# Two transformer layers: windowed, latent and relative attention with expert feed-forward blocks

A Trainium2 kernel in raw Bass, and a series of changes to it. Each change is traced through the code, then its result is given.

The kernel is written engine by engine: each engine runs its own program with a loop `Fori(0, B)` over the batch, and only semaphores order the engines against each other. Three attentions ("win", "mla", "rel") split queries and keys into three bf16 parts, store them to DRAM scratch and load them back as stacked rows of `q_stack` and `k_stack`, so that one 128-row matmul sums the part products. Rows 112 and 113 of `q_stack` carry the negated maximum for "win" and "mla" against key rows of 1.0, while rows 64 to 111 are used only by "rel" and are zeroed in `k_stack` again at the end of each iteration. SP loads `q_stack` and ACT loads `k_stack`; the tensor engine waits for `s_stk` and `s_stkk` before it forms scores. DVE takes maxima, splits and normalises, ACT does the exponentials, and Pool computes powers.

## The inputs

The reference program's inputs, by name, type and shape:

~~~text
L0_attn_x: float32 [16, 512, 128]
L0_attn_Wq: float32 [128, 128]
L0_attn_bq: float32 [128]
L0_attn_Wk: float32 [128, 128]
L0_attn_bk: float32 [128]
L0_attn_Wv: float32 [128, 128]
L0_attn_bv: float32 [128]
L0_attn_Wo: float32 [128, 128]
L0_attn_bo: float32 [128]
L0_ffn_g1: float32 [128]
L0_ffn_Wq: float32 [128, 128]
L0_ffn_Wdkv: float32 [128, 64]
L0_ffn_Wuk: float32 [64, 128]
L0_ffn_Wuv: float32 [64, 128]
L0_ffn_Wo: float32 [128, 128]
L0_ffn_g2: float32 [128]
L0_ffn_gate_w: float32 [128, 8]
L0_ffn_w1: float32 [8, 128, 256]
L0_ffn_w2: float32 [8, 256, 128]
L1_attn_Wq: float32 [128, 128]
L1_attn_bq: float32 [128]
L1_attn_Wk: float32 [128, 128]
L1_attn_bk: float32 [128]
L1_attn_Wv: float32 [128, 128]
L1_attn_bv: float32 [128]
L1_attn_Wo: float32 [128, 128]
L1_attn_bo: float32 [128]
L1_attn_rel_emb: float32 [511, 8]
L1_ffn_centroid: float32 [8, 128]
L1_ffn_Wg: float32 [8, 128, 342]
L1_ffn_bg: float32 [8, 342]
L1_ffn_W1: float32 [8, 128, 342]
L1_ffn_b1: float32 [8, 342]
L1_ffn_W2: float32 [8, 342, 128]
L1_ffn_b2: float32 [8, 128]
~~~

## The kernel

This version passes the check below. Parts that the changes do not touch are left out, as marked.

~~~python
from contextlib import ExitStack
import concourse.bass as bass
from concourse import mybir
F32 = mybir.dt.float32
BF16 = mybir.dt.bfloat16
ALU = mybir.AluOpType
ACT = mybir.ActivationFunctionType
AX = mybir.AxisListType
def two_layers(nc, dram):
    B, T, D = dram["L0_attn_x"].shape
    H, DH = 16, 8
    HT = H // 2
    LB = 32
    P = 128
    NT = T // P
    E = dram["L0_ffn_gate_w"].shape[1]
    F0 = dram["L0_ffn_w1"].shape[2]
    F1 = dram["L1_ffn_Wg"].shape[2]
    C0 = F0 // P
    C1 = 3
    CW = F1 // C1
    LAT = dram["L0_ffn_Wdkv"].shape[1]
    WIN = 32
    WQ = P + WIN
    SCALE = float(DH) ** -0.5
    LOW = -1e30
    NREL = dram["L1_attn_rel_emb"].shape[0]
    QP = 3 * T + 1
    VW = 16
    SHIFT = 112
    NCONST = 28
    MLA_MAX = [(j, h0, n, n // 2) for half in (0, HT) for j, n in ((0, 8), (1, 4), (2, 2), (3, 2))
               for h0 in range(half, half + HT, n)]
    WIN_MAX = [(j, h0) for half in (0, HT) for j in range(NT) for h0 in range(half, half + HT, 4)]
    NS = NT * (P // LB) * 2
    NSQ = NS // NT
    ctx = ExitStack()
    with ctx:
        def sb(name, shape, dt=F32):
            return ctx.enter_context(nc.sbuf_tensor(name, shape, dt))
        def sem(name):
            return ctx.enter_context(nc.semaphore(name))
        names = ["L0_attn_Wq", "L0_attn_Wk", "L0_attn_Wv", "L0_attn_Wo", "L0_ffn_Wq", "L0_ffn_Wo",
                 "L1_attn_Wq", "L1_attn_Wk", "L1_attn_Wv", "L1_attn_Wo"]
        W = {n: sb("w_" + n, [P, D]) for n in names}
# ... lines 46 to 77 left out
        q_stack = sb("q_stack", [P, H, T], BF16)
        k_stack = sb("k_stack", [P, H, T], BF16)
        probs = sb("probs", [P, 2 * 4 * 1280])
        v0 = sb("v0", [P, NT, H, VW])
# ... lines 82 to 102 left out
        wt_full = sb("wt_full", [E, T])
        wt_mid = sb("wt_mid", [E, T], BF16)
        negmax = sb("negmax", [P, 2, 4 * HT, NT])
        cpart = sb("cpart", [NT * HT, 2, 2, P], BF16)
        rden = sb("rden", [P, NT, H])
        top = sb("top", [P, 8, NT, E])
        tc = sb("tc", [P, 8, NT])
        wparts = sb("wparts", [P, T], BF16)
        wt_f = c_t[0:E, :]
        mcol = sb("mcol", [P, 2, HT * LB])
        cm = sb("cm", [P, 2])
        pause = sb("pause", [P, 1])
        crow = sb("crow", [P, P], BF16)
        crow_mid = sb("crow_mid", [2, P])
        hid_a = probs[:, 0:3 * T].rearrange("p (n t) -> p n t", n=3)
        hid_b = probs[:, 3 * T:6 * T].rearrange("p (n t) -> p n t", n=3)
        hid_c = probs[:, 6 * T:9 * T].rearrange("p (n t) -> p n t", n=3)
        y_t = probs[:, 9 * T:10 * T]
        PS = ctx.enter_context(nc.psum_tensor("ps", [P, 8, 512], F32))
        scr = {(a, n): nc.dram_tensor(f"scr_{a}_{n}", [3 * DH, H, T], BF16, kind="Internal").ap()
               for a, names in (("win", ("q", "k")), ("mla", ("q", "k")), ("rel", ("qe", "qo", "k")))
               for n in names}
        zrow_d = nc.dram_tensor("zrow_d", [2, H * T], BF16, kind="Internal").ap()
        rel_d = nc.dram_tensor("rel_d", [3, DH, 1024], BF16, kind="Internal").ap()
        ATT = ("win", "mla", "rel")
# ... lines 128 to 139 left out
        s_xr = sem("xr_done")
        s_tr = sem("xn_transposed")
        s_xnt = sem("xn_t_copied")
        s_proj = {a: sem("qk_projected_" + a) for a in ATT}
        s_vproj = {a: sem("v_projected_" + a) for a in ATT}
        s_lat = sem("latent_projected")
        s_ct = sem("c_t_copied")
        s_qkf = {a: sem("qk_copied_" + a) for a in ATT}
        s_parts = {a: sem("parts_split_" + a) for a in ATT}
        s_v = {a: sem("v_copied_" + a) for a in ATT}
        s_scr = {a: sem("parts_stored_" + a) for a in ATT}
        s_stk = {a: sem("q_stack_loaded_" + a) for a in ATT}
        s_zero = sem("upper_key_rows_cleared")
        s_stkk = {a: sem("k_stack_loaded_" + a) for a in ATT}
        s_sc = {a: sem("scores_for_max_" + a) for a in ("win", "mla")}
        s_mx = {a: sem("max_taken_" + a) for a in ("win", "mla")}
        s_mxt = {a: sem("max_transposed_" + a) for a in ("win", "mla")}
        s_cp = {a: sem("max_split_" + a) for a in ("win", "mla")}
        s_sh = {(a, n): sem(f"shift_rows_{n}_loaded_{a}") for a in ("win", "mla") for n in range(2)}
        s_st = {a: sem("scores_t_" + a) for a in ("win", "mla")}
        s_ex = {a: sem("probs_ready_" + a) for a in ATT}
        s_pv = {a: sem("pv_done_" + a) for a in ATT}
        s_or = {a: sem("o_raw_copied_" + a) for a in ATT}
        s_ort = {a: sem("o_raw_transposed_" + a) for a in ATT}
        s_on = {a: sem("o_normalised_" + a) for a in ATT}
# ... lines 165 to 189 left out
        s_x2 = sem("x2_done")
        s_out = sem("zero_rows_and_out_stored")
        s_rs = sem("rel_scores")
        s_rm = sem("rel_max_over_key_tiles")
# ... lines 194 to 196 left out
        s_rcs = sem("rel_max_split")
        s_rsh = sem("rel_scores_shifted")
        s_link2 = sem("rel_vector_chain")
        block = ctx.enter_context(nc.Block())
        col_loads = [(col[n][:], dram[n].rearrange("(p o) -> p o", o=1)) for n in cols]
        loads = [(W[n][:], dram[n]) for n in names] + [
# ... lines 203 to 206 left out
            (wu[:], dram["L1_ffn_W1"].rearrange("e c f -> c e f")),
            (bv0[:], dram["L0_attn_bv"].rearrange("(o d) -> o d", o=1).to_broadcast([P, D])),
            (bv1[:], dram["L1_attn_bv"].rearrange("(o d) -> o d", o=1).to_broadcast([P, D])),
            (tmp[:].rearrange("p a b -> p (a b)"),
             dram["L1_ffn_centroid"].rearrange("(o e) d -> o (e d)", o=1)[:, 0:4 * D].to_broadcast([P, 4 * D])),
            (x1[:].rearrange("p a b -> p (a b)"),
             dram["L1_ffn_centroid"].rearrange("(o e) d -> o (e d)", o=1)[:, 4 * D:8 * D].to_broadcast([P, 4 * D])),
        ] + col_loads
        for e in range(E):
            loads.append((w2[:, e, :, :], dram["L0_ffn_w2"][e].rearrange("(c p) d -> p c d", p=P)))
            loads.append((wd[:, e, :, :], dram["L1_ffn_W2"][e].rearrange("(c p) d -> p c d", p=CW)))
        bias_loads = [(bg[:], dram["L1_ffn_bg"]),
                      (bu[:], dram["L1_ffn_b1"])]
        NLOAD = 16 * (len(loads) + 2)
        SCR = {"win": 16 * 6, "mla": 16 * 6, "rel": 16 * 9}
        QST = {"win": 16 * 4, "mla": 16 * 4, "rel": 16 * 7}
        KST = {"win": 16 * 3, "mla": 16 * 3, "rel": 16 * 6}
        @block.sync
        def _(sp):
            rel_t = dram["rel_emb_t"]
            tail = NREL - 256
            relx = probs[0:DH, 0:1024]
            sp.dma_start(relx[:, 0:256], rel_t[:, tail:NREL]).then_inc(s_relx, 16)
            sp.dma_start(relx[:, 256:256 + NREL], rel_t).then_inc(s_relx, 16)
            with nc.allow_non_contiguous_dma(reason="one row repeated, and short biases"):
                for dst, src in bias_loads:
                    sp.dma_start(dst.rearrange("p e c -> p (e c)"), src).then_inc(s_load, 16)
                for dst, src in loads:
                    sp.dma_start(dst, src).then_inc(s_load, 16)
            sp.wait_ge(s_vset, 1)
            sp.dma_start(zrow_d.rearrange("a (b c) -> (a b) c", c=P), wparts[:, 0:P]).then_inc(s_out, 16)
            sp.wait_ge(s_vset, 2)
            sp.wait_ge(s_out, 16)
            sp.dma_start(k_stack[64:SHIFT].rearrange("p h t -> p (h t)"),
                         zrow_d[0:1].to_broadcast([SHIFT - 64, H * T])).then_inc(s_zero, 16)
            for p in range(3):
                sp.dma_start(rel_d[p], k_stack[0:DH, 2 * p:2 * p + 2, :].rearrange("p a b -> p (a b)"))\
                  .then_inc(s_rel_sp, 16)
            sp.wait_ge(s_rel_sp, 48)
            for n in range(2):
                for s, p in enumerate((0, 1, 2, 0, 1, 0)):
                    sp.dma_start(rel_stack[64 * n + DH * s:64 * n + DH * s + DH, n:2 * T],
                                 rel_d[p][:, 0:2 * T - n]).then_inc(s_rel_ld, 16)
            sp.wait_ge(s_load, NLOAD)
            sp.wait_ge(s_vset, 3)
            sp.wait_ge(s_out, 16)
            with sp.Fori(0, B) as i:
                def store_parts(a):
                    sp.wait_ge(s_parts[a], i * 2 + 2)
                    for p in range(3):
                        if a == "rel":
                            parts = (("qe", q_parts[:, p * T:p * T + T]),
                                     ("qo", q_parts[:, 3 * T + p * T:3 * T + p * T + T]))
                        else:
                            parts = (("q", q_plain[:, p, :]),)
                        for n, src in parts + (("k", k_parts[:, p, :]),):
                            dst = scr[a, n][DH * p:DH * p + DH].rearrange("d h t -> h d t")
                            sp.dma_start(dst, src).then_inc(s_scr[a], 16)
                def load_q_stack(a):
                    sp.wait_ge(s_scr[a], i * SCR[a] + SCR[a])
                    sp.dma_start(q_stack[SHIFT:SHIFT + 2].rearrange("p h t -> p (h t)"), zrow_d)\
                      .then_inc(s_stk[a], 16)
                    for n, name in enumerate(("qe", "qo") if a == "rel" else ("q",)):
                        for s, m, p in ((0, 3, 0), (3, 2, 1), (5, 1, 2)):
                            r = 64 * n + DH * s
                            src = scr[a, name][DH * p:DH * p + DH].rearrange("(o d) h t -> o d (h t)", o=1)
                            sp.dma_start(q_stack[r:r + DH * m], src.to_broadcast([m, DH, H * T]))\
                              .then_inc(s_stk[a], 16)
                def load_shift(a, half):
                    sp.wait_ge(s_cp[a], i * 2 + half + 1)
                    for p in range(2):
                        dst = q_stack[SHIFT + p:SHIFT + p + 1, half * HT:half * HT + HT]\
                            .rearrange("o h (j q) -> o (h j) q", j=NT)
                        sp.dma_start(dst, cpart[:, half, p, :]).then_inc(s_sh[a, half], 16)
                sp.dma_start(x[:], dram["L0_attn_x"][i].rearrange("(j p) d -> p j d", p=P)).then_inc(s_x, 16)
                store_parts("win")
                load_q_stack("win")
                store_parts("mla")
                load_shift("win", 0)
                load_shift("win", 1)
                sp.wait_ge(s_pv["win"], i * 4 + 4)
                load_q_stack("mla")
                load_shift("mla", 0)
                load_shift("mla", 1)
                store_parts("rel")
                sp.wait_ge(s_pv["mla"], i * 4 + 4)
                load_q_stack("rel")
                sp.wait_ge(s_rsh, i * NS + NS)
                sp.dma_start(k_stack[64:SHIFT].rearrange("p h t -> p (h t)"),
                             zrow_d[0:1].to_broadcast([SHIFT - 64, H * T])).then_inc(s_zero, 16)
                sp.wait_ge(s_x2, i + 1)
                sp.dma_start(dram["out"][i].rearrange("(j p) d -> p j d", p=P), x1[:]).then_inc(s_out, 16)
            sp.wait_ge(s_out, 16 * B + 16)
        @block.gpsimd
        def _(pool):
            made = [0]
            def done(ins):
                made[0] += 1
                ins.then_inc(s_const, 1)
            def after():
                pool.wait_ge(s_const, made[0])
            done(pool.memset(ident[:], 0.0))
            done(pool.memset(causal_qk[:], 0.0))
            done(pool.memset(causal_kq[:], 0.0))
            done(pool.memset(band_qk[:], 0.0))
            done(pool.memset(band_kq[:], 0.0))
            done(pool.memset(sel_w[:], 0.0))
            done(pool.memset(sel_c[:], 0.0))
            done(pool.memset(power[:, 0, :], 0.5))
            done(pool.memset(power[:, 1, :], -0.5))
            for e in range(E):
                done(pool.memset(rev[:, :, e:e + 1], float(E - e)))
            after()
            def keep(t, op, fill, base, pattern, mult):
                done(pool.affine_select(out=t, in_=t, compare_op=op, fill=fill, base=base,
                                        pattern=pattern, channel_multiplier=mult))
            keep(ident[:], ALU.not_equal, 1.0, 0, [[-1, P]], 1)
            keep(causal_qk[:], ALU.is_ge, LOW, 0, [[-1, P]], 1)
            keep(causal_kq[:], ALU.is_ge, LOW, 0, [[1, P]], -1)
            keep(band_qk[:], ALU.is_ge, LOW, WIN, [[-1, WQ]], 1)
            keep(band_kq[:], ALU.is_ge, LOW, 0, [[1, WQ]], -1)
            for n in range(3):
                keep(sel_w[:], ALU.not_equal, 1.0, -32 * n, [[-1, E], [0, P]], 1)
                after()
            for n in range(2):
                keep(sel_c[:], ALU.not_equal, 1.0, -32 * n, [[-1, 2], [0, P]], 1)
                after()
            keep(band_qk[:], ALU.is_ge, LOW, WIN - 1 - WIN, [[1, WQ]], -1)
            keep(band_kq[:], ALU.is_ge, LOW, WIN - 1, [[-1, WQ]], 1)
            with pool.Fori(0, B) as i:
                def power_of(n):
                    pool.wait_ge(s_gs, i * 5 + n + 1)
                    if n == 4:
                        nc.gpsimd.tensor_tensor(top[:, 0], top[:, 7],
                                                power[:, 0, :].rearrange("p (j e) -> p j e", e=E),
                                                ALU.pow).then_inc(s_pow, 1)
                    else:
                        nc.gpsimd.tensor_tensor(rstd[:], rvar[:], power[:, 1, 0:NT], ALU.pow).then_inc(s_pow, 1)
                power_of(0)
                power_of(1)
                power_of(2)
                power_of(3)
                power_of(4)
        @block.scalar
        def _(act):
            def ident_of(out, in_, bias=0.0, scale=1.0):
                return nc.scalar.activation(out, in_, ACT.Identity, bias=bias, scale=scale)
            act.wait_ge(s_load, NLOAD)
            act.wait_ge(s_vset, 3)
            with act.Fori(0, B) as i:
                def copy_qk(a, qbank, kbank, bq, bks):
                    if a != "win":
                        act.wait_ge(s_parts[{"mla": "win", "rel": "mla"}[a]], i * 2 + 2)
                    act.wait_ge(s_proj[a], i * 2 + 1)
                    ident_of(q_f[:], PS[:, qbank, :], bias=bq).then_inc(s_qkf[a], 1)
                    act.wait_ge(s_proj[a], i * 2 + 2)
                    ident_of(k_f[:], PS[:, kbank, :], bias=bks, scale=SCALE).then_inc(s_qkf[a], 1)
                def load_k_stack(a):
                    act.wait_ge(s_scr[a], i * SCR[a] + SCR[a])
                    for n in range(2 if a == "rel" else 1):
                        for s, m in ((0, 3), (3, 2), (5, 1)):
                            r = 64 * n + DH * s
                            act.dma_start(k_stack[r:r + DH * m], scr[a, "k"][0:DH * m]).then_inc(s_stkk[a], 16)
                act.wait_ge(s_tr, i * 3 + 1)
                ident_of(xn_t[:], PS[:, 0, :]).then_inc(s_xnt, 1)
                act.wait_ge(s_tr, i * 3 + 2)
                ident_of(h_t[:], PS[:, 1, :], scale=col["L0_ffn_g1"][:, 0:1]).then_inc(s_xnt, 1)
                act.wait_ge(s_lat, i + 1)
                ident_of(c_t[:], PS[0:LAT, 6, :]).then_inc(s_ct, 1)
                copy_qk("win", 2, 3, col["L0_attn_bq"][:, 0:1], bk0s[:, 0:1])
                copy_qk("mla", 5, 7, 0.0, 0.0)
                load_k_stack("win")
                for n in range(H // 2):
                    if n >= 4 and n % 2 == 0:
                        act.wait_ge(s_pv["win"], i * 4 + n // 2 - 1)
                    act.wait_ge(s_st["win"], i * (H // 2) + n + 1)
                    b = 3 * (n % 2)
                    p4 = probs[:, (n // 2) % 2 * 5120:(n // 2) % 2 * 5120 + 2560].rearrange("p (r c) -> p r c", r=4)
                    p2 = p4[:, 2 * (n % 2):2 * (n % 2) + 2, :]
                    nc.scalar.activation(p2[:, :, 0:3 * WQ], PS[:, b:b + 2, 0:3 * WQ], ACT.Exp)
                    nc.scalar.activation(p2[:, :, 3 * WQ:3 * WQ + P],
                                         PS[:, b + 2, 0:2 * P].rearrange("p (r c) -> p r c", r=2),
                                         ACT.Exp).then_inc(s_ex["win"], 1)
                act.wait_ge(s_pv["win"], i * 4 + 4)
                load_k_stack("mla")
                for h in range(H):
                    if h >= 8 and h % 4 == 0:
                        act.wait_ge(s_pv["mla"], i * 4 + h // 4 - 1)
                    act.wait_ge(s_st["mla"], i * H + h + 1)
                    b = 3 * (h % 2)
                    o = (h // 4) % 2 * 5120 + (h % 4) * 1280
                    nc.scalar.activation(probs[:, o:o + 1280],
                                         PS[:, b:b + 3, :].rearrange("p b c -> p (b c)")[:, 0:1280],
                                         ACT.Exp).then_inc(s_ex["mla"], 1)
                act.wait_ge(s_mo, i + 1)
                ident_of(y_t, PS[:, 5, :]).then_inc(s_moc, 1)
                act.wait_ge(s_rt, i + 1)
                ident_of(h_t[:], PS[:, 7, :], scale=col["L0_ffn_g2"][:, 0:1]).then_inc(s_h2, 1)
                act.wait_ge(s_gd[0], i + 1)
                nc.scalar.activation(tc[:, 5], tc[:, 4], ACT.Exp).then_inc(s_ge[0], 1)
                N0 = E * C0
                for n in range(N0):
                    act.wait_ge(s_up[0], i * N0 + n + 1)
                    if n >= 3:
                        act.wait_ge(s_hid[0], i * N0 + n - 2)
                    nc.scalar.activation(hid_a[:, n % 3], PS[:, n % 4, :], ACT.Silu).then_inc(s_si[0], 1)
                act.wait_ge(s_yo[0], i + 1)
                ident_of(y_t, PS[:, 6, :], bias=col["L0_attn_bo"][:, 0:1]).then_inc(s_yc[0], 1)
                act.wait_ge(s_tr, i * 3 + 3)
                ident_of(xn_t[:], PS[:, 0, :]).then_inc(s_xnt, 1)
                copy_qk("rel", 1, 2, col["L1_attn_bq"][:, 0:1], bk1s[:, 0:1])
                load_k_stack("rel")
                act.wait_ge(s_gd[1], i + 1)
                nc.scalar.activation(tc[:, 5], tc[:, 4], ACT.Exp).then_inc(s_ge[1], 1)
                pr = probs[:, 0:NT * H * P].rearrange("p (k h l) -> p k h l", k=NT, h=H)
                for t in range(NS):
                    q, hh = t // 2, t % 2
                    if t >= NSQ and t % NSQ == 0:
                        act.wait_ge(s_pv["rel"], i * 4 + t // NSQ)
                    act.wait_ge(s_rsh, i * NS + t + 1)
                    b = 2 * (t % 3)
                    l = q % (P // LB) * LB
                    nc.scalar.activation(pr[:, :, hh * HT:hh * HT + HT, l:l + LB],
                                         PS[:, b:b + 2, :].rearrange("p b (k h l) -> p (b k) h l", k=2, h=HT),
                                         ACT.Exp).then_inc(s_ex["rel"], 1)
                N1 = E * C1
                for n in range(N1):
                    act.wait_ge(s_up[1], i * N1 + n + 1)
                    if n >= 3:
                        act.wait_ge(s_hu, i * N1 + n - 2)
                    nc.scalar.activation(hid_a[0:CW, n % 3], PS[0:CW, 2 * (n % 2), :], ACT.Silu,
                                         bias=bg[:, n // C1, n % C1:n % C1 + 1]).then_inc(s_si[1], 1)
                act.wait_ge(s_yo[1], i + 1)
                ident_of(y_t, PS[:, 6, :], bias=col["L1_attn_bo"][:, 0:1]).then_inc(s_yc[1], 1)
        NLINK = 74
        @block.vector
        def _(dve):
            v = nc.vector
            cnt = [0]
            def link0(ins):
                cnt[0] += 1
                ins.then_inc(s_link0, 1)
                dve.wait_ge(s_link0, cnt[0])
            v.memset(wparts[:], 0.0).then_inc(s_vset, 1)
            v.memset(rel_stack[:], 0.0)
            v.memset(q_stack[:], 0.0)
            v.memset(k_stack[0:96], 0.0)
            v.memset(k_stack[96:P], 1.0)
            v.memset(crow[:], 0.0)
            v.memset(q_parts[:], 0.0)
# ... lines 457 to 459 left out
            link0(v.memset(vm[:], 0.0))
            v.memset(v0[:, :, :, DH:DH + 1], 1.0)
            v.memset(vm[:, :, :, DH:DH + 1], 1.0)
            dve.wait_ge(s_relx, 32)
            relx = probs[0:DH, 0:1024]
            link0(v.tensor_copy(relx[:, 256 + NREL:1024],
                                relx[:, 255 + NREL:256 + NREL].to_broadcast([DH, 1024 - 256 - NREL])))
            rp = [k_stack[0:DH, 2 * p:2 * p + 2, :].rearrange("p a b -> p (a b)") for p in range(3)]
            link0(v.tensor_copy(rp[0], relx))
            link0(v.tensor_tensor(relx, relx, rp[0], ALU.subtract))
# ... lines 470 to 482 left out
            with dve.Fori(0, B) as i:
                def link(ins):
                    cnt[0] += 1
                    ins.then_inc(s_link, 1)
                    dve.wait_ge(s_link, i * NLINK + cnt[0])
                def norm(src, dst, n, eps, rms, out_sem, out_value):
# ... lines 489 to 495 left out
                    if rms:
                        link(v.tensor_tensor(rvar[:], mv[:, :, 0], mv[:, :, 0], ALU.mult))
                        link(v.tensor_tensor(rvar[:], rvar[:], mv[:, :, 1], ALU.add))
                        v.tensor_scalar_add(rvar[:], rvar[:], eps).then_inc(s_gs, 1)
                    else:
                        v.tensor_scalar_add(rvar[:], mv[:, :, 1], eps).then_inc(s_gs, 1)
                    dve.wait_ge(s_pow, i * 5 + n + 1)
                    for j in range(NT):
                        if rms:
                            last = v.tensor_scalar_mul(dst[:, j], src[:, j], rstd[:, j:j + 1])
                        else:
                            last = v.tensor_scalar(dst[:, j], src[:, j], mv[:, j, 0:1], rstd[:, j:j + 1],
                                                   ALU.subtract, ALU.mult)
                    last.then_inc(out_sem, 1)
                    dve.wait_ge(out_sem, out_value)
                def split_parts(a):
                    if a != "win":
                        before = {"mla": "win", "rel": "mla"}[a]
                        dve.wait_ge(s_scr[before], i * SCR[before] + SCR[before])
                    dve.wait_ge(s_qkf[a], i * 2 + 2)
                    if a == "rel":
# ... lines 517 to 530 left out
                def copy_v(a, dst, bank, bias):
                    dve.wait_ge(s_vproj[a], i + 1)
                    out = dst[:, :, :, 0:DH]
                    src = PS[:, bank, :].rearrange("p (j h d) -> p j h d", j=NT, h=H)
                    if bias is None:
                        v.tensor_copy(out, src).then_inc(s_v[a], 1)
                    else:
                        for j in range(NT):
                            last = v.tensor_tensor(out[:, j], src[:, j],
                                                   bias[:].rearrange("p (h d) -> p h d", h=H), ALU.add)
                        last.then_inc(s_v[a], 1)
                def split_max(a, half):
                    dve.wait_ge(s_mxt[a], i * 2 + half + 1)
                    if a == "mla":
                        dve.wait_ge(s_sh["win", half], i * 32 + 32)
                    src = PS[0:NT * HT, 6, half * P:half * P + P]
                    link(v.tensor_copy(cpart[:, half, 0], src))
                    v.tensor_tensor(cpart[:, half, 1], src, cpart[:, half, 0], ALU.subtract).then_inc(s_cp[a], 1)
                def copy_o_raw(a):
                    for g in range(4):
                        dve.wait_ge(s_pv[a], i * 4 + g + 1)
                        v.tensor_copy(o_raw[:, g, :], PS[:, 6 + g % 2, :]).then_inc(s_or[a], 1)
                def normalise(a):
                    dve.wait_ge(s_ort[a], i + 1)
                    src = PS[:, 0:4, :].rearrange("p j (h c) -> p j h c", h=H)
                    link(v.reciprocal(rden[:], src[:, :, :, DH]))
                    for j in range(NT):
                        last = v.tensor_tensor(o_tok[:, j].rearrange("p (h d) -> p h d", h=H), src[:, j, :, 0:DH],
                                               rden[:, j].rearrange("p (h o) -> p h o", o=1).to_broadcast([P, H, DH]),
                                               ALU.mult)
                    last.then_inc(s_on[a], 1)
                    dve.wait_ge(s_ot[a], i + 1)
                    v.tensor_copy(o_t[a][:], PS[:, 4, :]).then_inc(s_otc[a], 1)
                def spread(t):
                    return t.rearrange("p (j o) -> p j o", o=1).to_broadcast([P, NT, E])
# ... lines 566 to 586 left out
                def split_combine(k, bank):
                    dve.wait_ge(s_cbt[k], i + 1)
                    src = PS[0:E, bank, :]
                    v.tensor_copy(wt_full[:], src)
                    link(v.tensor_copy(wparts[0:E], src))
                    link(v.tensor_tensor(wt_f, src, wparts[0:E], ALU.subtract))
                    link(v.tensor_copy(wt_mid[:], wt_f))
                    v.tensor_copy(wparts[32:32 + E], wt_mid[:])
                    link(v.tensor_tensor(wt_f, wt_f, wt_mid[:], ALU.subtract))
                    v.tensor_copy(wparts[64:64 + E], wt_f).then_inc(s_wp[k], 1)
# ... lines 597 to 630 left out
                norm(xn, tmp, 2, 1e-6, True, s_rr, i + 1)
                dve.wait_ge(s_out, i * 16 + 16)
                v.tensor_tensor(x1[:], x[:], xn[:], ALU.add).then_inc(s_x1, 1)
                dve.wait_ge(s_lg[0], i + 1)
# ... lines 635 to 667 left out
                def link2(ins):
                    cnt2[0] += 1
                    ins.then_inc(s_link2, 1)
                    dve.wait_ge(s_link2, i * 2 * NS + cnt2[0])
                def max_tile(t):
                    b = 2 * (t % 3)
                    dve.wait_ge(s_rs, base + t + 1)
                    src = PS[:, b:b + 2, :].rearrange("p b (k c) -> p c (b k)", k=2)
                    if t >= 2:
                        dve.wait_ge(s_rmt, base + t - 1)
                    v.tensor_reduce(mcol[:, t % 2], src, AX.X, ALU.max).then_inc(s_rm, 1)
                def max_row(t):
                    dve.wait_ge(s_rmt, base + t + 1)
                    v.tensor_reduce(cm[:], PS[:, 6, 0:2 * P].rearrange("p (c k) -> p c k", c=2), AX.X, ALU.max,
                                    negate=True).then_inc(s_rc, 1)
                    dve.wait_ge(s_rct, base + t + 1)
                    src = PS[0:2, 6, 2 * P:3 * P]
                    if t >= 1:
                        dve.wait_ge(s_rsh, base + t)
                    link2(v.tensor_copy(crow[0:2], src))
                    link2(v.tensor_tensor(crow_mid[:], src, crow[0:2], ALU.subtract))
                    v.tensor_copy(crow[32:34], crow_mid[:]).then_inc(s_rcs, 1)
                def copy_quarter(q):
                    dve.wait_ge(s_pv["rel"], i * 4 + q + 1)
                    v.tensor_copy(o_raw[:, :, q * P:q * P + P],
                                  PS[:, 7, :].rearrange("p (g l) -> p g l", g=4)).then_inc(s_or["rel"], 1)
                for t in range(NS + 1):
                    if t >= 1:
                        max_row(t - 1)
                    if t < NS:
                        max_tile(t)
                    if t > NSQ and t % NSQ == 1 and t < NS:
                        copy_quarter(t // NSQ - 1)
                copy_quarter(NT - 1)
# ... lines 702 to 721 left out
        def _(pe):
# ... lines 723 to 726 left out
            with pe.Fori(0, B) as i:
                def transpose_tiles(bank, src):
                    for j in range(NT):
                        last = nc.tensor.transpose(PS[:, bank, j * P:j * P + P], src[:, j, :], ident[:])
                    return last
                def by_token(bank, x_t, w, n):
                    for j in range(NT):
                        last = mm(PS[:, bank, j * n:j * n + n], x_t[:, j * P:j * P + P], w, start=True, stop=True)
                    return last
                def transpose_max(a, half, groups):
                    pe.wait_ge(s_mx[a], i * groups + (half + 1) * groups // 2)
                    nc.tensor.transpose(PS[:, 6, half * P:half * P + P],
                                        negmax[:, half].rearrange("p h j -> p (h j)"), ident[:])\
                      .then_inc(s_mxt[a], 1)
                def finish(a):
                    for j in range(NT):
                        for g in range(4):
                            last = nc.tensor.transpose(PS[:, j, g * P:g * P + P], o_raw[:, g, j * P:j * P + P], ident[:])
                    last.then_inc(s_ort[a], 1)
                    pe.wait_ge(s_on[a], i + 1)
                    transpose_tiles(4, o_tok).then_inc(s_ot[a], 1)
# ... lines 748 to 754 left out
                by_token(4, xn_t, W["L0_attn_Wv"][:], D).then_inc(s_vproj["win"], 1)
                pe.wait_ge(s_xnt, i * 3 + 2)
                mm(PS[:, 5, :], W["L0_ffn_Wq"][:], h_t[:], start=True, stop=True).then_inc(s_proj["mla"], 1)
                mm(PS[0:LAT, 6, :], wdkv[:], h_t[:], start=True, stop=True).then_inc(s_lat, 1)
                pe.wait_ge(s_ct, i + 1)
                mm(PS[:, 7, :], wuk[:], c_t[:], start=True, stop=True).then_inc(s_proj["mla"], 1)
                by_token(0, c_t, wuv[:], D).then_inc(s_vproj["mla"], 1)
                pe.wait_ge(s_qkf["mla"], i * 2 + 2)
                pe.wait_ge(s_v["win"], i + 1)
                pe.wait_ge(s_v["mla"], i + 1)
                pe.wait_ge(s_stk["win"], i * QST["win"] + QST["win"])
                pe.wait_ge(s_stkk["win"], i * KST["win"] + KST["win"])
                pe.wait_ge(s_zero, i * 16 + 16)
                for n, (j, h0) in enumerate(WIN_MAX):
                    b = 2 * (n % 3)
                    lo = WIN if j == 0 else 0
                    if n >= 3:
                        pe.wait_ge(s_mx["win"], i * 16 + n - 2)
                    for r in range(4):
                        h = h0 + r
                        c = (r % 2) * WQ
                        out = PS[:, b + r // 2, c + lo:c + WQ]
                        mm(out, q_stack[:, h, j * P:j * P + P], k_stack[:, h, j * P - WIN + lo:j * P + P],
                           start=(r % 2 == 0), stop=True, skip_group_check=True)
                        last = mm(out, identb[:], band_qk[:, lo:WQ], start=False, stop=True, skip_group_check=True)
# ... lines 780 to 783 left out
                def win_scores(n):
# ... lines 785 to 789 left out
                    for r in range(2):
                        h = 2 * n + r
                        for kt in range(NT):
                            w = WQ if kt < NT - 1 else P
                            out = PS[:, b + r, kt * WQ:kt * WQ + w] if kt < NT - 1 else PS[:, b + 2, r * P:r * P + P]
                            first = kt == 0 or (kt == NT - 1 and r == 0)
                            mm(out, k_stack[:, h, kt * P:kt * P + P], q_stack[:, h, kt * P:kt * P + w],
                               start=first, stop=True, skip_group_check=True)
                            last = mm(out, identb[:], band_kq[:, 0:w], start=False, stop=True, skip_group_check=True)
                    last.then_inc(s_st["win"], 1)
                def win_pv(g):
# ... lines 801 to 806 left out
                    for kt in range(NT):
                        w = WQ if kt < NT - 1 else P
                        for r in range(4):
                            last = mm(PS[32 * r:32 * r + VW, 6 + g % 2, kt * P:kt * P + w],
                                      v0[:, kt, 4 * g + r, :], p4[:, r, kt * WQ:kt * WQ + w],
                                      start=(kt == 0), stop=True, skip_group_check=True,
                                      tile_position=(0, 32 * r))
                    last.then_inc(s_pv["win"], 1)
                for n in range(8):
                    win_scores(n)
# ... lines 817 to 821 left out
                pe.wait_ge(s_stk["mla"], i * QST["mla"] + QST["mla"])
                pe.wait_ge(s_stkk["mla"], i * KST["mla"] + KST["mla"])
                pe.wait_ge(s_otc["win"], i + 1)
                for n, (j, h0, nh, per) in enumerate(MLA_MAX):
# ... lines 826 to 829 left out
                    for r in range(nh):
                        h = h0 + r
                        c = (r % per) * keys
                        mm(PS[:, b + r // per, c:c + keys], q_stack[:, h, j * P:j * P + P], k_stack[:, h, 0:keys],
                           start=(r % per == 0), stop=True, skip_group_check=True)
                        last = mm(PS[:, b + r // per, c + keys - P:c + keys], identb[:], causal_qk[:],
# ... lines 836 to 840 left out
                def mla_scores(h):
# ... lines 842 to 846 left out
                    for kt, (bank, c, first) in enumerate(((0, 0, True), (1, 0, True), (2, 0, True), (1, 384, False))):
                        w = T - kt * P
                        mm(PS[:, b + bank, c:c + w], k_stack[:, h, kt * P:kt * P + P], q_stack[:, h, kt * P:T],
                           start=first, stop=True, skip_group_check=True)
                        last = mm(PS[:, b + bank, c:c + P], identb[:], causal_kq[:], start=False, stop=True,
                                  skip_group_check=True)
                    last.then_inc(s_st["mla"], 1)
                def mla_pv(g):
# ... lines 855 to 860 left out
                    for kt, c in enumerate((0, 512, 1024, 896)):
                        w = T - kt * P
                        for r in range(4):
                            last = mm(PS[32 * r:32 * r + VW, 6 + g % 2, kt * P:T], vm[:, kt, 4 * g + r, :],
                                      p4[:, r, c:c + w], start=(kt == 0), stop=True, skip_group_check=True,
                                      tile_position=(0, 32 * r))
                    last.then_inc(s_pv["mla"], 1)
                for h in range(H):
                    mla_scores(h)
# ... lines 870 to 882 left out
                def spread_combine(k, e):
                    C = (C0, C1)[k]
                    if e >= 2:
                        pe.wait_ge(s_hid[k], i * E * C + (e - 1) * C)
                    mm(PS[:, 4 + e % 2, :], sel_w[:, e, :], wparts[:], start=True, stop=True).then_inc(s_wb[k], 1)
                def up0(n):
                    e, c = n // C0, n % C0
                    if n >= 4:
                        pe.wait_ge(s_si[0], i * E * C0 + n - 3)
                    mm(PS[:, n % 4, :], w1[:, e, c * P:c * P + P], h_t[:], start=True, stop=True)\
                      .then_inc(s_up[0], 1)
# ... lines 894 to 928 left out
                pe.wait_ge(s_stk["rel"], i * QST["rel"] + QST["rel"])
                pe.wait_ge(s_stkk["rel"], i * KST["rel"] + KST["rel"])
                base = i * NS
                def scores(t, kt):
# ... lines 933 to 947 left out
                def transpose_tile_max(t):
                    pe.wait_ge(s_rm, base + t + 1)
                    for c in range(2):
                        last = nc.tensor.transpose(PS[:, 6, c * P:c * P + P], mcol[:, t % 2, c * P:c * P + P],
                                                   ident[:])
                    last.then_inc(s_rmt, 1)
                def transpose_row_max(t):
                    pe.wait_ge(s_rc, base + t + 1)
                    nc.tensor.transpose(PS[0:2, 6, 2 * P:3 * P], cm[:], ident[:]).then_inc(s_rct, 1)
                def shift(t):
                    pe.wait_ge(s_rcs, base + t + 1)
                    for k in range(4):
                        for c in range(2):
                            last = mm(PS[:, 2 * (t % 3) + k // 2, (k % 2) * 2 * P + c * P:(k % 2) * 2 * P + c * P + P],
                                      sel_c[:, c, :], crow[:], start=False, stop=True, skip_group_check=True)
                    last.then_inc(s_rsh, 1)
                def sum_quarter(q):
                    pe.wait_ge(s_ex["rel"], base + (q + 1) * NSQ)
                    if q >= 1:
                        pe.wait_ge(s_or["rel"], i * 4 + q)
                    pr = probs[:, 0:NT * H * P].rearrange("p (k h l) -> p k h l", k=NT, h=H)
                    for g in range(4):
                        for kt in range(NT):
                            for r in range(4):
                                last = mm(PS[32 * r:32 * r + VW, 7, g * P:g * P + P], v0[:, kt, 4 * g + r, :],
                                          pr[:, kt, 4 * g + r, :], start=(g == 0 and kt == 0), stop=True,
                                          skip_group_check=True, tile_position=(0, 32 * r))
                    last.then_inc(s_pv["rel"], 1)
                for t in range(NS + 2):
                    if t < NS:
# ... lines 978 to 993 left out
                def up1(n):
                    e, c = n // C1, n % C1
                    if n >= 2:
                        pe.wait_ge(s_hu, i * E * C1 + n - 1)
                    mm(PS[0:CW, 2 * (n % 2), :], wg[:, e, c * CW:c * CW + CW], xn_t[:], start=True, stop=True)
                    mm(PS[0:CW, 2 * (n % 2) + 1, :], wu[:, e, c * CW:c * CW + CW], xn_t[:], start=True, stop=True)\
                      .then_inc(s_up[1], 1)
# ... lines 1001 to 1017 left out
_TRANSPOSED = ["L0_attn_Wq", "L0_attn_Wk", "L0_attn_Wv", "L0_attn_Wo",
               "L1_attn_Wq", "L1_attn_Wk", "L1_attn_Wv", "L1_attn_Wo"]
def kernel(**inputs):
# ... lines 1021 to 1034 left out
    for name, a in arrays.items():
        dram[name] = nc.dram_tensor("in_" + name, a.shape, mybir.dt.from_np(a.dtype), kind="ExternalInput").ap()
    dram["L1_attn_rel_emb"] = inputs["L1_attn_rel_emb"]
    x = arrays["L0_attn_x"]
    dram["out"] = nc.dram_tensor("out", x.shape, mybir.dt.from_np(x.dtype), kind="ExternalOutput").ap()
# ... lines 1040 to 1043 left out
~~~

## The check

Each version is built for the chip and then run in the instruction-level simulator with its race detector on. The run must end, and the outputs must be finite and agree with the reference within bounds. A version can fail by a data race (a PSUM bank conflict among them), a semaphore race, a deadlock, NaN or inf, wrong values, a read of memory that it has not written, or a refusal by the build. The simulator fills memory that was never written with NaN and refuses most reads of bytes that still belong to an earlier tile.

## Change 1, to the kernel above

~~~diff
--- before.py
+++ after.py
@@ -112,6 +112,7 @@
         mcol = sb("mcol", [P, 2, HT * LB])
         cm = sb("cm", [P, 2])
         pause = sb("pause", [P, 1])
+        pool_pause = sb("pool_pause", [P, 1])
         crow = sb("crow", [P, P], BF16)
         crow_mid = sb("crow_mid", [2, P])
         hid_a = probs[:, 0:3 * T].rearrange("p (n t) -> p n t", n=3)
@@ -236,9 +237,6 @@
             sp.wait_ge(s_vset, 1)
             sp.dma_start(zrow_d.rearrange("a (b c) -> (a b) c", c=P), wparts[:, 0:P]).then_inc(s_out, 16)
             sp.wait_ge(s_vset, 2)
-            sp.wait_ge(s_out, 16)
-            sp.dma_start(k_stack[64:SHIFT].rearrange("p h t -> p (h t)"),
-                         zrow_d[0:1].to_broadcast([SHIFT - 64, H * T])).then_inc(s_zero, 16)
             for p in range(3):
                 sp.dma_start(rel_d[p], k_stack[0:DH, 2 * p:2 * p + 2, :].rearrange("p a b -> p (a b)"))\
                   .then_inc(s_rel_sp, 16)
@@ -764,7 +762,6 @@
                 pe.wait_ge(s_v["mla"], i + 1)
                 pe.wait_ge(s_stk["win"], i * QST["win"] + QST["win"])
                 pe.wait_ge(s_stkk["win"], i * KST["win"] + KST["win"])
-                pe.wait_ge(s_zero, i * 16 + 16)
                 for n, (j, h0) in enumerate(WIN_MAX):
                     b = 2 * (n % 3)
                     lo = WIN if j == 0 else 0
~~~

The change adds a buffer `pool_pause`, deletes the pre-loop DMA that zeroes `k_stack[64:SHIFT]` with a wait on `s_out` before it, and deletes the tensor engine's wait on `s_zero`. Two things are to be checked: whether rows 64 to `SHIFT` add nothing to the first iteration's scores, and whether each end-of-iteration zeroing of `k_stack` lands before the next iteration's `WIN_MAX` matmuls.

DVE sets `q_stack[:]` to 0.0, `k_stack[0:96]` to 0.0 and `k_stack[96:P]` to 1.0. In the first iteration the "win" and "mla" loads write `q_stack` rows 0 to 47, 112 and 113. Rows 64 to 111 first receive the "qo" parts in the "rel" load. Until then every product over rows 64 to 111 is 0 times 0 or 0 times 1, so they add nothing. `zrow_d` is still covered by the `sp.wait_ge(s_out, 16)` before the loop.

The zeroing of an iteration is issued on SP. Later on that queue come the next iteration's six `store_parts("win")` DMAs, 16 heads against 128 rows, so each uses all 16 DMA engines. The Trainium skill's page "DMA: Bandwidth & Descriptors" states that a semaphore increment lands only after every earlier write of its DMA engine. SP and ACT start the stack loads once `s_scr["win"]` has all 96 increments of that iteration, and the tensor engine awaits those loads through `s_stk` and `s_stkk`. The zeros have landed before `WIN_MAX` reads them.

Verdict: it passes the check.

Result: the version passed the check.

## Change 2, on top of change 1

~~~diff
--- before.py
+++ after.py
@@ -150,7 +150,6 @@
         s_v = {a: sem("v_copied_" + a) for a in ATT}
         s_scr = {a: sem("parts_stored_" + a) for a in ATT}
         s_stk = {a: sem("q_stack_loaded_" + a) for a in ATT}
-        s_zero = sem("upper_key_rows_cleared")
         s_stkk = {a: sem("k_stack_loaded_" + a) for a in ATT}
         s_sc = {a: sem("scores_for_max_" + a) for a in ("win", "mla")}
         s_mx = {a: sem("max_taken_" + a) for a in ("win", "mla")}
@@ -221,7 +220,7 @@
         NLOAD = 16 * (len(loads) + 2)
         SCR = {"win": 16 * 6, "mla": 16 * 6, "rel": 16 * 9}
         QST = {"win": 16 * 4, "mla": 16 * 4, "rel": 16 * 7}
-        KST = {"win": 16 * 3, "mla": 16 * 3, "rel": 16 * 6}
+        KST = {"win": 16 * 4, "mla": 16 * 3, "rel": 16 * 6}
         @block.sync
         def _(sp):
             rel_t = dram["rel_emb_t"]
@@ -289,9 +288,6 @@
                 store_parts("rel")
                 sp.wait_ge(s_pv["mla"], i * 4 + 4)
                 load_q_stack("rel")
-                sp.wait_ge(s_rsh, i * NS + NS)
-                sp.dma_start(k_stack[64:SHIFT].rearrange("p h t -> p (h t)"),
-                             zrow_d[0:1].to_broadcast([SHIFT - 64, H * T])).then_inc(s_zero, 16)
                 sp.wait_ge(s_x2, i + 1)
                 sp.dma_start(dram["out"][i].rearrange("(j p) d -> p j d", p=P), x1[:]).then_inc(s_out, 16)
             sp.wait_ge(s_out, 16 * B + 16)
@@ -340,11 +336,25 @@
                                                 ALU.pow).then_inc(s_pow, 1)
                     else:
                         nc.gpsimd.tensor_tensor(rstd[:], rvar[:], power[:, 1, 0:NT], ALU.pow).then_inc(s_pow, 1)
+                def load_k_stack(a):
+                    pool.wait_ge(s_scr[a], i * SCR[a] + SCR[a])
+                    pool.memset(pool_pause[:], 0.0)
+                    if a == "win":
+                        pool.dma_start(k_stack[64:SHIFT].rearrange("p h t -> p (h t)"),
+                                       zrow_d[0:1].to_broadcast([SHIFT - 64, H * T])).then_inc(s_stkk[a], 16)
+                    for n in range(2 if a == "rel" else 1):
+                        for s, m in ((0, 3), (3, 2), (5, 1)):
+                            r = 64 * n + DH * s
+                            pool.dma_start(k_stack[r:r + DH * m], scr[a, "k"][0:DH * m]).then_inc(s_stkk[a], 16)
                 power_of(0)
                 power_of(1)
+                load_k_stack("win")
+                pool.wait_ge(s_pv["win"], i * 4 + 4)
+                load_k_stack("mla")
                 power_of(2)
                 power_of(3)
                 power_of(4)
+                load_k_stack("rel")
         @block.scalar
         def _(act):
             def ident_of(out, in_, bias=0.0, scale=1.0):
@@ -359,12 +369,6 @@
                     ident_of(q_f[:], PS[:, qbank, :], bias=bq).then_inc(s_qkf[a], 1)
                     act.wait_ge(s_proj[a], i * 2 + 2)
                     ident_of(k_f[:], PS[:, kbank, :], bias=bks, scale=SCALE).then_inc(s_qkf[a], 1)
-                def load_k_stack(a):
-                    act.wait_ge(s_scr[a], i * SCR[a] + SCR[a])
-                    for n in range(2 if a == "rel" else 1):
-                        for s, m in ((0, 3), (3, 2), (5, 1)):
-                            r = 64 * n + DH * s
-                            act.dma_start(k_stack[r:r + DH * m], scr[a, "k"][0:DH * m]).then_inc(s_stkk[a], 16)
                 act.wait_ge(s_tr, i * 3 + 1)
                 ident_of(xn_t[:], PS[:, 0, :]).then_inc(s_xnt, 1)
                 act.wait_ge(s_tr, i * 3 + 2)
@@ -373,7 +377,6 @@
                 ident_of(c_t[:], PS[0:LAT, 6, :]).then_inc(s_ct, 1)
                 copy_qk("win", 2, 3, col["L0_attn_bq"][:, 0:1], bk0s[:, 0:1])
                 copy_qk("mla", 5, 7, 0.0, 0.0)
-                load_k_stack("win")
                 for n in range(H // 2):
                     if n >= 4 and n % 2 == 0:
                         act.wait_ge(s_pv["win"], i * 4 + n // 2 - 1)
@@ -386,7 +389,6 @@
                                          PS[:, b + 2, 0:2 * P].rearrange("p (r c) -> p r c", r=2),
                                          ACT.Exp).then_inc(s_ex["win"], 1)
                 act.wait_ge(s_pv["win"], i * 4 + 4)
-                load_k_stack("mla")
                 for h in range(H):
                     if h >= 8 and h % 4 == 0:
                         act.wait_ge(s_pv["mla"], i * 4 + h // 4 - 1)
@@ -413,7 +415,6 @@
                 act.wait_ge(s_tr, i * 3 + 3)
                 ident_of(xn_t[:], PS[:, 0, :]).then_inc(s_xnt, 1)
                 copy_qk("rel", 1, 2, col["L1_attn_bq"][:, 0:1], bk1s[:, 0:1])
-                load_k_stack("rel")
                 act.wait_ge(s_gd[1], i + 1)
                 nc.scalar.activation(tc[:, 5], tc[:, 4], ACT.Exp).then_inc(s_ge[1], 1)
                 pr = probs[:, 0:NT * H * P].rearrange("p (k h l) -> p k h l", k=NT, h=H)
~~~

The change moves `load_k_stack` to the GpSimd queue, makes the `k_stack[64:SHIFT]` zeroing part of its `"win"` load counted in `s_stkk`, and removes `s_zero`. Two things are to be checked: whether every `k_stack` write on that queue follows the last matmul reading the rows' earlier contents, and whether the in-order `power_of` and `load_k_stack` waits form no cycle with the other engines.

Pool passes `power_of(0)` only after DVE raises `s_gs` in that iteration, behind the previous iteration's `copy_quarter(NT - 1)` and its wait for the last "rel" sums. The "mla" load waits for `s_pv["win"]` at `i * 4 + 4`. The "rel" parts come from `copy_qk("rel")`, behind ACT's 16 waits on `s_st["mla"]`. The `k_stack` writes follow the old reads.

The "win" load makes four DMAs, 64 increments against `16 * 4`, and of Pool's loads `s_pv["win"]` needs only the "win" ones, so no circle stops Pool before its "mla" call.

`pool.memset(pool_pause[:], 0.0)` runs in the "win" call without a `then_inc`. The "mla" call then writes the same buffer after waits on `s_pv["win"]` and `s_scr["mla"]`, raised by matmuls and DMAs. The last Pool completion signalled is `power_of(1)` on `s_pow`, before the first memset. The Trainium skill's page "GPSIMD Engine Reference" says completion does not hold back the next Pool instruction, so the two writes are a race to the detector. A chip is unharmed: each core writes its own 16 partitions in turn, both times 0.0.

Verdict: it fails with a data race.

Result: the version failed with a data race.

~~~text
RaceCondition: Single-core race (core 0)
WRITE(pool_pause) without proper synchronization with prior op WRITE(pool_pause) which is Pool instruction #38, but this WRITE is only synchronized with Pool instructions through #37.
Prior Instruction I-297 :  PL Memset wait:S[parts_stored_win]>=R[Pool_tmp_294] out=[dt.float32@pool_pause_set:[[1, 128], [1, 1]]] mode=Const constant=0 
Current Instruction I-308 :  PL Memset wait:S[parts_stored_mla]>=R[Pool_tmp_294] out=[dt.float32@pool_pause_set:[[1, 128], [1, 1]]] mode=Const constant=0 
~~~

## Change 3, to the kernel above

~~~diff
--- before.py
+++ after.py
@@ -764,7 +764,6 @@
                 pe.wait_ge(s_v["mla"], i + 1)
                 pe.wait_ge(s_stk["win"], i * QST["win"] + QST["win"])
                 pe.wait_ge(s_stkk["win"], i * KST["win"] + KST["win"])
-                pe.wait_ge(s_zero, i * 16 + 16)
                 for n, (j, h0) in enumerate(WIN_MAX):
                     b = 2 * (n % 3)
                     lo = WIN if j == 0 else 0
~~~

The change deletes the tensor engine's wait on `s_zero` before the `WIN_MAX` loop and keeps both DMAs that zero `k_stack[64:SHIFT]`. Two things are to be checked: whether the pre-loop zeroing is ordered before the first iteration's `k_stack` reads by some other wait, and whether the end-of-iteration zeroing is ordered before the next iteration's `WIN_MAX` matmuls.

The pre-loop zeroing of `k_stack[64:SHIFT]` is issued on SP, followed on the same queue by the first iteration's six `store_parts("win")` DMAs. Those move 128 rows into a destination led by 16 heads, so each runs on all 16 DMA engines. The Trainium skill's page "DMA: Bandwidth & Descriptors" states that descriptors are consumed in ring order and that an increment lands only after every earlier write of its DMA engine. `s_scr["win"]` at 96 therefore shows the zeros in place. SP's `load_q_stack("win")` and ACT's `load_k_stack("win")` both wait for that 96, and the tensor engine waits for their DMAs at `s_stk["win"]` 64 and `s_stkk["win"]` 48 before `WIN_MAX`.

The zeroing at the end of iteration i follows `sp.wait_ge(s_rsh, i * NS + NS)`. Behind it on SP stand the six stores of iteration i + 1, again on 16 engines. Both stack loads of that iteration need `s_scr["win"]` at 96 * (i + 2), which those engines reach only after their zero writes. `WIN_MAX` of iteration i + 1 waits for both loads, so it reads cleared rows.

Verdict: it passes the check.

Result: the version passed the check.
